# A change to a kernel

A Trainium2 kernel in raw Bass. Each change is traced through the code before it is run; then its result is given, and at the end why.

## The inputs

The reference program's inputs, by name, type and shape:

~~~text
r_users: int32 [1024]
r_items: int32 [1024]
L0_rec_user_emb: float32 [12500, 64]
L0_rec_item_emb: float32 [25000, 64]
L0_rec_rows: int32 [375000]
L0_rec_cols: int32 [375000]
L0_rec_vals: float32 [375000]
L0_rec_phi3: float32 [12500, 64]
L0_rec_phi4: float32 [64, 1000]
L0_rec_phi2: float32 [12500, 1000]
L0_rec_user_lm_T: float32 [1000, 64]
L0_rec_item_lm: float32 [25000, 64]
~~~

## The kernel

This version passes the check below. Parts that the changes do not touch are left out, as marked.

~~~python
import numpy as np
import concourse.bass as bass
from concourse import mybir
from contextlib import ExitStack
def rec_kernel(nc, r_users, r_items, user_emb, item_emb, rows, cols, vals, phi3, phi4, phi2, user_lm_T,
               item_lm, out):
    f32, f16, i32, i16 = mybir.dt.float32, mybir.dt.float16, mybir.dt.int32, mybir.dt.int16
    ALU = mybir.AluOpType
    ACT = mybir.ActivationFunctionType
    AX = mybir.AxisListType
    P = 128
    N_USERS, DIM = user_emb.shape
    N_ITEMS = item_emb.shape[0]
    N_NODES = N_USERS + N_ITEMS
    NNZ = rows.shape[0]
    BATCH = r_users.shape[0]
    M_PHI = phi2.shape[1]
    LAYERS = 3
    BLOCKS = -(-N_NODES // P)
    BUCKETS = BLOCKS + 1
    STREAMS = 5
    FULL = NNZ // P
    TAIL = NNZ - FULL * P
    SCOLS = -(-(FULL + 1) // (2 * STREAMS)) * 2
    COLS = SCOLS * STREAMS
    SBODIES = SCOLS // 2
    HALF = 8
    LOOKS = 2
    CHUNKS = -(-((COLS * P + BUCKETS * P) // P) // (2 * LOOKS * HALF)) * 2 * LOOKS * HALF
    LOOK_BODIES = CHUNKS // (2 * LOOKS * HALF)
    BODIES = CHUNKS // (2 * HALF)
    MAPCOLS = -(-CHUNKS // P)
    GROUPS = BATCH // P
    SLOTS = 2 * GROUPS
    KT = 8
    CREDIT = 1
    KS = M_PHI // KT
    tables = [nc.dram_tensor(f"table{l}", (P * BUCKETS, DIM), f32, kind="Internal").ap() for l in range(LAYERS)]
    sorted_dram = nc.dram_tensor("sorted_edges", (P * CHUNKS, 3), f32, kind="Internal").ap()
    first_dram = nc.dram_tensor("chunk_first_node", (MAPCOLS * P,), f16, kind="Internal").ap()
    nodes_dram = nc.dram_tensor("batch_nodes", (P * SLOTS,), f32, kind="Internal").ap()
    ctx = ExitStack()
    with ctx:
        def sb(name, shape, dt=f32):
            return ctx.enter_context(nc.sbuf_tensor(name, shape, dt))
        def pb(name, shape, dt=f32):
            return ctx.enter_context(nc.psum_tensor(name, shape, dt))
        def sem(name):
            return ctx.enter_context(nc.semaphore(name))
        acc = sb("acc", [P, (BUCKETS + HALF - 1) * DIM])
        raw_rows = acc[:, 0:COLS].bitcast(i32)
        raw_cols = acc[:, COLS:2 * COLS].bitcast(i32)
        raw_vals = acc[:, 2 * COLS:3 * COLS]
        scratch_i = acc[:, 3 * COLS:4 * COLS].bitcast(i32)
        hi = acc[:, 4 * COLS:5 * COLS]
        rec = sb("rec", [P, COLS, 3])
        rec_s = rec[:, :, :].rearrange("p (s c) f -> p s c f", s=STREAMS)
        srt = sb("srt", [P, CHUNKS, 3])
        phi2_g = srt[:, :, :].rearrange("p c f -> p (c f)")[:, 0:GROUPS * M_PHI].rearrange("p (g m) -> p g m", g=GROUPS)
        def carver(flat):
            at = [0]
            def carve(shape, dt=f32):
                width = int(np.prod(shape[1:]))
                words = width if dt in (f32, i32) else -(-width // 2)
                part = flat[0:shape[0], at[0]:at[0] + words]
                at[0] += words
                assert at[0] <= flat.shape[1]
                if dt != f32:
                    part = part.bitcast(dt)
                if len(shape) == 2:
                    return part
                names = "abc"[:len(shape) - 1]
                return part.rearrange(f"p ({' '.join(names)}) -> p {' '.join(names)}", **dict(zip(names, shape[1:])))
# ... lines 74 to 79 left out
        KB = 3
        BP = BUCKETS // KB
        TS = 8
        TW = CHUNKS // TS
        iota_i = sb("iota_i", [P, BUCKETS], i32)
        iota_b = sb("iota_b", [P, BUCKETS], f16)
        iota_r = sb("iota_r", [P, P])
        tmap_i = sb("tmap_i", [P, MAPCOLS], i32)
        tmap = sb("tmap", [P, MAPCOLS])
        ident = sb("ident", [P, P])
        assert CHUNKS % 8 == 0 and BUCKETS % 3 == 0
        ident_h = sb("ident_h", [P, P], f16)
        ones = sb("ones", [P, P], f16)
        below = sb("below", [P, P], f16)
        rest = sb("rest", [P, P], f16)
        onehot = for_sort([P, 2, STREAMS, BUCKETS], f16)
        picked = for_sort([P, BUCKETS])
        pos = sb("pos", [P, 2, STREAMS])
        pos_i = sb("pos_i", [P, 2, STREAMS], i32)
# ... lines 99 to 102 left out
        bucket_is = onehot[:, :, :, :].rearrange("p a s b -> p (a s b)")[:, 0:2 * KB * TW].rearrange("p (a c t) -> p a c t", a=2, c=KB)
        base = for_sort([P, STREAMS + 1, BUCKETS])
        cnt = for_sort([P, BUCKETS])
        cnt_i = for_sort([P, BUCKETS], i32)
        nch_i = for_sort([P, BUCKETS], i32)
        nch = for_sort([P, BUCKETS])
        ends = for_sort([P, BUCKETS])
        zero_b = for_sort([P, BUCKETS])
        blk = sb("blk", [P, MAPCOLS])
        first_16 = sb("first_16", [P, MAPCOLS], f16)
        ahead = sb("ahead", [1, CHUNKS], i16)
        first_d = acc[:, 0:CHUNKS]
        window = sb("window", [1, CHUNKS // HALF], i32)
        first = sb("first", [P, CHUNKS], f16)
        zero_h = sb("zero_h", [P, P], f16)
        zero_w = sb("zero_w", [P, HALF * DIM], f16)
# ... lines 119 to 121 left out
        wantedT = sb("wantedT", [BP, KB, P], f16)
        wanted_at = sb("wanted_at", [P, CHUNKS], f16)
        low = sb("low", [P, 2, HALF])
        flags = sb("flags", [P, CHUNKS], f16)
        wanted = sb("wanted", [P, BUCKETS], f16)
        wanted_8 = sb("wanted_8", [P, 2, HALF], f16)
        look_low = sb("look_low", [P, 2, HALF])
        look = for_layers([P, 2, HALF, P], f16)
        lookT = for_layers([P, 2, HALF, P], f16)
        row_base = sb("row_base", [P, 1])
        row_base_i = sb("row_base_i", [P, 1], i32)
        keys = after_layers([P, CHUNKS])
        top = after_layers([P, 8])
        valid = after_layers([P, 2, 8])
# ... lines 136 to 178 left out
        banks = [pb(f"bank{i}", [P, 512]) for i in range(8)]
        count = [banks[s][:, 0:BUCKETS] for s in range(STREAMS)]
        s_load = sem("s_load")
        s_tab0 = sem("s_tab0")
# ... lines 183 to 216 left out
        s_wanted = sem("s_wanted")
        s_look = [sem(f"s_look{h}") for h in range(2)]
        s_turned = [sem(f"s_turned{h}") for h in range(2)]
        s_lookT = [sem(f"s_lookT{h}") for h in range(2)]
        s_asked = [sem(f"s_asked{h}") for h in range(2)]
        s_flag = [sem(f"s_flag{h}") for h in range(2)]
        s_low = sem("s_low")
        s_windows = sem("s_windows")
# ... lines 225 to 228 left out
        s_wat = sem("s_wat")
        s_llow = sem("s_llow")
        s_fold = sem("s_fold")
        s_win = sem("s_win")
# ... lines 233 to 254 left out
        UR = N_USERS - U0 * P
        I0 = P - UR
        IB = (N_ITEMS - I0) // P
        IR = N_ITEMS - I0 - IB * P
        @block.sync
        def _(sp):
# ... lines 261 to 282 left out
            sp.wait_ge(s_map, 16)
            sp.dma_start(first[:, :], first_dram[0:CHUNKS].partition_broadcast(P)).then_inc(s_map, 16)
            for h in range(2):
                sp.wait_ge(s_scat[h], 16 * STREAMS * SBODIES)
# ... lines 287 to 289 left out
            for l in range(LAYERS - 1):
                sp.wait_ge(s_add, CREDIT + 2 * BODIES * (l + 1))
                sp.dma_start(tables[l + 1].rearrange("(p b) d -> p (b d)", p=P), acc[:, 0:BUCKETS * DIM]).then_inc(s_tab, 16)
            sp.dma_start(phi4_sb, phi4).then_inc(s_lmw, 16)
            sp.dma_start(ulm, user_lm_T.rearrange("(c k) d -> k c d", k=KS)).then_inc(s_lmw, 16)
# ... lines 295 to 301 left out
        def _(pool):
            pool.iota(iota_i[:, :], pattern=[[1, BUCKETS]], base=0, channel_multiplier=0).then_inc(s_const, 1)
            pool.iota(tmap_i[:, :], pattern=[[1, MAPCOLS]], base=0, channel_multiplier=MAPCOLS).then_inc(s_const, 1)
            pool.memset(ones[:, :], 1.0).then_inc(s_const, 1)
            pool.memset(ident[:, :], 0.0).then_inc(s_const, 1)
            pool.iota(row_base_i[:, :], pattern=[[0, 1]], base=0, channel_multiplier=CHUNKS).then_inc(s_const, 1)
            pool.iota(part_node_i[:, :], pattern=[[P * BP, KB]], base=0, channel_multiplier=P).then_inc(s_const, 1)
            pool.memset(zero_h[:, :], 0.0).then_inc(s_const, 1)
# ... lines 310 to 317 left out
            pool.wait_ge(s_zsrt, 16)
            with pool.Fori(0, SBODIES) as i:
                for h in range(2):
                    pool.wait_ge(s_recs[h], i + 1)
                    pool.wait_ge(s_pos[h], i + 1)
                    pool.nop(nofuse=True)
                    for s in range(STREAMS):
                        pool.indirect_dma_start(sorted_dram, bass.IndirectOffsetOnAxis(pos_out[:, h, s:s + 1], 0),
                                                rec_out[:, h, s, :], None).then_inc(s_scat[h], 16)
            pool.wait_ge(s_tab0, 112)
            for l in range(LAYERS - 1):
                if l:
                    pool.wait_ge(s_tab, 16 * l)
                with pool.Fori(0, BODIES) as k:
                    for h in range(2):
                        pool.wait_ge(s_idx[l][h], k + 1)
                        pool.nop(nofuse=True)
                        for j in range(HALF):
                            pool.indirect_dma_start(got[:, h, j, :], None, tables[l],
                                                    bass.IndirectOffsetOnAxis(idx[:, h, j:j + 1], 0))\
                                .then_inc(s_got[l][h], 16)
            pool.wait_ge(s_add, CREDIT + 2 * BODIES * (LAYERS - 1))
            for g in range(GROUPS):
                for dst, src, side in ((phi2_g, phi2, 0), (phi3_g, phi3, 0), (ilm_g, item_lm, 1)):
                    pool.indirect_dma_start(dst[:, g, :], None, src, bass.IndirectOffsetOnAxis(r_idx[:, side, g:g + 1], 0))\
                        .then_inc(s_lmg, 16)
            pool.wait_ge(s_tab, 16 * (LAYERS - 1))
            for l in range(LAYERS):
                for side in range(2):
                    for g in range(GROUPS):
                        pool.indirect_dma_start(tabs_g[:, l, side * GROUPS + g, :], None, tables[l],
                                                bass.IndirectOffsetOnAxis(t_idx[:, side, g:g + 1], 0)).then_inc(s_light, 16)
            pool.wait_ge(s_rounds, 1)
            turns = pool.value_load(rounds_i[0:1, 0:1], min_val=1, max_val=CHUNKS // 8)
            def find(r, b):
                pool.wait_ge(s_at, r + 1)
                pool.nop(nofuse=True)
                for j in range(8):
                    pool.indirect_dma_start(found[:, b, j, :], None, sorted_dram,
                                            bass.IndirectOffsetOnAxis(at_i[:, j:j + 1], 0)).then_inc(s_found, 16)
                pool.wait_ge(s_src, r + 1)
                pool.nop(nofuse=True)
                for j in range(8):
                    pool.indirect_dma_start(source[:, b, j, :], None, tables[LAYERS - 1],
                                            bass.IndirectOffsetOnAxis(src_i[:, b, j:j + 1], 0)).then_inc(s_source[b], 16)
            with pool.Fori(0, turns) as r:
                for b in range(2):
                    find(r * 2 + b, b)
        @block.scalar
        def _(act):
            act.wait_ge(s_records, 1)
            def stage_records(i, h, first):
                if not first:
                    act.wait_ge(s_scat[h], i * (16 * STREAMS))
                act.activation(rec_out[:, h, :, :], rec_s[:, :, bass.ds(i * 2 + h, 1), :].rearrange("p s c f -> p s (c f)"), ACT.Copy)\
                   .then_inc(s_recs[h], 1)
            for h in range(2):
                stage_records(0, h, True)
            with act.Fori(1, SBODIES) as i:
                for h in range(2):
                    stage_records(i, h, False)
            act.wait_ge(s_srt, 16)
            def stage_indices(l, k, h):
                act.wait_ge(s_prod[l][h], k + 1)
                here = bass.ds(k * (2 * HALF) + h * HALF, HALF)
                act.activation(idx[:, h, :], srt[:, here, 2], ACT.Copy).then_inc(s_idx[l][h], 1)
                act.activation(val[:, h, :], srt[:, here, 1], ACT.Copy).then_inc(s_val[l][h], 1)
            def look_ups(k, h):
                for n in range(LOOKS):
                    b = n % 2
                    turn = k * LOOKS + (h * (LOOKS // 2) + n // 2)
                    act.wait_ge(s_turned[b], turn + 2)
                    act.activation(wanted_8[:, b, :], wanted_at[:, bass.ds(k * (2 * LOOKS * HALF) + (h * LOOKS + n) * HALF, HALF)], ACT.Copy)
                    act.activation(lookT[:, b, :, :].rearrange("p j e -> p (j e)"), banks[2 + b][:, :].bitcast(f16), ACT.Copy)\
                       .then_inc(s_lookT[b], 1)
                    act.wait_ge(s_asked[b], turn + 1)
                    act.activation(flags[:, bass.ds(k * (2 * LOOKS * HALF) + (h * LOOKS + n) * HALF, HALF)],
                                   banks[4][:, b * HALF:(b + 1) * HALF], ACT.Copy).then_inc(s_flag[b], 1)
            act.wait_ge(s_wT, 1)
            act.activation(wantedT[:, :, :].rearrange("b c r -> b (c r)"), banks[7][0:BP, :].bitcast(f16)[:, 0:KB * P], ACT.Copy).then_inc(s_wTc, 1)
            for n in range(TS):
                act.wait_ge(s_expanded, n + 1)
                act.activation(wanted_at[:, n * TW:(n + 1) * TW], banks[5 + n % 2][:, 0:TW], ACT.Copy).then_inc(s_wat, 1)
            for l in range(LAYERS - 1):
                stage_indices(l, 0, 0)
                stage_indices(l, 0, 1)
                if l == 0:
                    with act.Fori(0, LOOK_BODIES) as k:
                        for h in range(2):
                            stage_indices(l, k + 1, h)
                            look_ups(k, h)
                with act.Fori(LOOK_BODIES if l == 0 else 0, BODIES - 1) as k:
                    for h in range(2):
                        stage_indices(l, k + 1, h)
        @block.tensor
        def _(pe):
            pe.wait_ge(s_const, 11)
            for q in range(SLOTS):
                pe.wait_ge(s_mark, q + 1)
                pe.matmul(banks[5][:, 0:BUCKETS], mark_lo[:, q % 2, :], onehot[:, 0, q % 2, :], start=(q == 0), stop=(q == SLOTS - 1))\
                  .then_inc(s_marked, 1)
            def histogram(i, h, first):
                pe.wait_ge(s_hoh[h], i + 1)
                for s in range(STREAMS):
                    last = pe.matmul(count[s], ones[:, :], onehot[:, h, s, :], start=first, stop=False, skip_group_check=True)
                last.then_inc(s_hused[h], 1)
            histogram(0, 0, True)
            histogram(0, 1, False)
            with pe.Fori(1, SBODIES) as i:
                for h in range(2):
                    histogram(i, h, False)
            pe.wait_ge(s_base, 1)
            for s in range(STREAMS):
                pe.matmul(count[s], ident[:, :], base[:, s, :], start=True, stop=False, skip_group_check=True)
            with pe.Fori(0, SBODIES) as i:
                for h in range(2):
                    pe.wait_ge(s_roh[h], i + 1)
                    for s in range(STREAMS):
                        pe.matmul(count[s], below[:, :], onehot[:, h, s, :], start=False, stop=False, skip_group_check=True)\
                          .then_inc(s_rank[h], 1)
                    for s in range(STREAMS):
                        pe.wait_ge(s_read[h], i * STREAMS + s + 1)
                        last = pe.matmul(count[s], rest[:, :], onehot[:, h, s, :], start=False, stop=False, skip_group_check=True)
                    last.then_inc(s_rused[h], 1)
            zeros_h = zero_w[:, :]
            def products(l, k, h):
                _, at = nc.values_load_multi_w_load_instructions(
                    ahead[0:1, bass.ds(k * (2 * HALF) + h * HALF, HALF)],
                    engines=[mybir.EngineType.PE], min_val=0, max_val=(HALF - 1) * DIM)
                pe.wait_ge(s_sel[l][h], k + 1)
                pe.wait_ge(s_free[l][h], k + 1)
                pe.wait_ge(s_got[l][h], k * (16 * HALF) + 16 * HALF)
                pe.matmul(banks[h][:, :], zero_h[:, :], zeros_h, start=True, stop=False, skip_group_check=True)
                for j in range(HALF):
                    last = pe.matmul(banks[h][:, bass.ds(at[j], DIM)], sel[:, h, j, :], got[:, h, j, :], start=False, stop=(j == HALF - 1), skip_group_check=True)
                last.then_inc(s_prod[l][h], 1)
            def look_ups(k, h):
                def turn_over(n):
                    b = n % 2
                    turn = k * LOOKS + (h * (LOOKS // 2) + n // 2)
                    pe.wait_ge(s_look[b], turn + 1)
                    for j in range(HALF):
                        last = pe.transpose(banks[2 + b][:, :].bitcast(f16)[:, j * P:(j + 1) * P], look[:, b, j, :], ident_h[:, :])
                    last.then_inc(s_turned[b], 1)
                def ask(n):
                    b = n % 2
                    turn = k * LOOKS + (h * (LOOKS // 2) + n // 2)
                    pe.wait_ge(s_lookT[b], turn + 1)
                    pe.wait_ge(s_flag[b], turn + 1)
                    for j in range(HALF):
                        last = pe.matmul(banks[4][:, b * HALF + j:b * HALF + j + 1], lookT[:, b, j, :], wanted_8[:, b, j:j + 1], start=True, stop=True)
                    last.then_inc(s_asked[b], 1)
                turn_over(0)
                for n in range(LOOKS):
                    if n + 1 < LOOKS:
                        turn_over(n + 1)
                    ask(n)
            pe.wait_ge(s_wanted, 1)
            for c in range(KB):
                last = pe.transpose(banks[7][0:BP, :].bitcast(f16)[:, c * P:(c + 1) * P], wanted[:, c * BP:(c + 1) * BP], ident_h[:, :])
            last.then_inc(s_wT, 1)
            pe.wait_ge(s_wTc, 1)
            for n in range(TS):
                pe.wait_ge(s_expand, n + 1)
                if n >= 2:
                    pe.wait_ge(s_wat, n - 1)
                for c in range(KB):
                    last = pe.matmul(banks[5 + n % 2][:, 0:TW], wantedT[:, c, :], bucket_is[0:BP, n % 2, c, :], start=(c == 0), stop=(c == KB - 1))
                last.then_inc(s_expanded, 1)
            pe.wait_ge(s_wat, TS)
            pe.wait_ge(s_windows, 1)
            for l in range(LAYERS - 1):
                for h in range(2):
                    pe.sem_inc(s_prod[l][h], 1)
                if l == 0:
                    for b in range(2):
                        pe.sem_inc(s_turned[b], 1)
                        pe.sem_inc(s_flag[b], 1)
                    with pe.Fori(0, LOOK_BODIES) as k:
                        for h in range(2):
                            products(l, k, h)
                            look_ups(k, h)
                with pe.Fori(LOOK_BODIES if l == 0 else 0, BODIES) as k:
                    for h in range(2):
                        products(l, k, h)
            pe.wait_ge(s_near, 2)
            pe.transpose(banks[4][0:1, 0:P], near, ident[:, :]).then_inc(s_nearT, 1)
            pe.wait_ge(s_rounds, 1)
            turns = pe.value_load(rounds_i[0:1, 0:1], min_val=1, max_val=CHUNKS // 8)
            for b in range(2):
                pe.matmul(banks[6 + b][:, :], zero_t[:, 0:P], zero_t[:, :], start=True, stop=False, skip_group_check=True)
            for i in range(2):
                pe.sem_inc(s_matched[i], 1)
            def spread(r, b):
                pe.wait_ge(s_source[b], r * (16 * 8) + 16 * 8)
                for j in range(8):
                    pe.wait_ge(s_match[j % 2], r * 8 + (b * 4 + j // 2 + 1))
                    for q in range(SLOTS):
                        last = pe.matmul(banks[6 + q // GROUPS][:, (q % GROUPS) * DIM:(q % GROUPS + 1) * DIM],
                                         match[:, j % 2, q * P:(q + 1) * P], source[:, b, j, :], start=False, stop=False, skip_group_check=True)
                    last.then_inc(s_matched[j % 2], 1)
            with pe.Fori(0, turns) as r:
                for b in range(2):
                    spread(r, b)
            pe.wait_ge(s_lmw, 32)
            for c in range(KT):
                last = pe.transpose(banks[2][0:KS, c * DIM:(c + 1) * DIM], phi4_sb[:, c * KS:(c + 1) * KS], ident[0:DIM, 0:DIM])
            last.then_inc(s_lm, 1)
            pe.wait_ge(s_lmc, 1)
            for c in range(KT):
                last = pe.matmul(banks[3][0:DIM, 0:DIM], phi4T[:, c, :], ulm[:, c, :], start=(c == 0), stop=(c == KT - 1))
            last.then_inc(s_lm, 1)
            pe.wait_ge(s_lmg, 16 * 3 * GROUPS)
            pe.wait_ge(s_lmc, 3)
            for g in range(GROUPS):
                if g:
                    pe.wait_ge(s_ftc, g)
                for c in range(4):
                    pe.transpose(banks[4][0:KS, c * P:(c + 1) * P], phi2_g[:, g, c * KS:(c + 1) * KS], ident[:, :])
                for c in range(4):
                    pe.transpose(banks[5][0:KS, c * P:(c + 1) * P], phi2_g[:, g, (c + 4) * KS:(c + 5) * KS], ident[:, :])
                pe.transpose(banks[1][0:DIM, 0:P], phi3_g[:, g, :], ident[:, :]).then_inc(s_ft, 1)
                pe.wait_ge(s_ftc, g + 1)
                for c in range(KT):
                    pe.matmul(banks[0][:, g * DIM:(g + 1) * DIM], featT[0:KS, c, :], ulm9[:, c, :], start=(c == 0), stop=False, skip_group_check=True)
                pe.matmul(banks[0][:, g * DIM:(g + 1) * DIM], featT[0:DIM, KT, :], w1[:, :], start=False, stop=True, skip_group_check=True)\
                  .then_inc(s_lm, 1)
        @block.vector
        def _(dve):
            steps = [0]
            def step(ins):
                steps[0] += 1
                ins.then_inc(s_prep, 1)
                dve.wait_ge(s_prep, steps[0])
            dve.memset(raw_rows[:, FULL:COLS], BLOCKS * P).then_inc(s_tail, 1)
            dve.memset(raw_cols[:, FULL:COLS], 0).then_inc(s_tail, 1)
            dve.memset(raw_vals[:, FULL:COLS], 0.0).then_inc(s_tail, 1)
            dve.memset(srt[:, :, :], 0.0).then_inc(s_vconst, 1)
            dve.memset(zero_b[:, :], 0.0).then_inc(s_vconst, 1)
# ... lines 557 to 559 left out
            def rstep(ins):
                n[0] += 1
                ins.then_inc(mark, 1)
                dve.wait_ge(mark, n[0])
# ... lines 564 to 572 left out
            rstep(dve.tensor_scalar(n_hi[:, :, :], n_i[:, :, :], 7, None, ALU.arith_shift_right))
            rstep(dve.scalar_tensor_tensor(t_idx[:, :, :], n_lo[:, :, :], float(BUCKETS), n_hi[:, :, :], ALU.mult, ALU.add))
            rstep(dve.tensor_copy(n_lo_f[:, :, :], n_lo[:, :, :]))
            rstep(dve.tensor_copy(n_hi_f[:, :, :], n_hi[:, :, :]))
# ... lines 577 to 591 left out
            dve.wait_ge(s_marked, SLOTS)
            step(dve.tensor_scalar(wanted[:, :], banks[5][:, 0:BUCKETS], 0.0, None, ALU.is_gt))
            dve.sem_inc(s_wanted, 1)
            dve.wait_ge(s_load, 96)
            step(dve.tensor_scalar(scratch_i, raw_rows, 7, None, ALU.arith_shift_right))
            step(dve.tensor_copy(hi, scratch_i))
            def one_hots(i, h, into):
                for s in range(STREAMS):
                    last = dve.tensor_scalar(onehot[:, h, s, :], iota_b[:, :], hi[:, bass.ds(i * 2 + (h + s * SCOLS), 1)], None, ALU.is_equal)
                last.then_inc(into[h], 1)
            for h in range(2):
                one_hots(0, h, s_hoh)
            with dve.Fori(1, SBODIES) as i:
                for h in range(2):
                    dve.wait_ge(s_hused[h], i)
# ... lines 607 to 609 left out
            step(dve.tensor_scalar(raw_rows, raw_cols, 7, None, ALU.arith_shift_right))
            step(dve.scalar_tensor_tensor(rec[:, :, 2], scratch_i, float(BUCKETS), raw_rows, ALU.mult, ALU.add))
            step(dve.tensor_copy(rec[:, :, 1], raw_vals))
            dve.sem_inc(s_records, 1)
# ... lines 614 to 627 left out
            for j in range(MAPCOLS):
                step(dve.tensor_scalar(picked[:, :], ends[:, :], tmap[:, j:j + 1], 0.0, ALU.is_le, ALU.add, accum_out=blk[:, j:j + 1]))
            step(dve.tensor_scalar(first_16[:, :], blk[:, :], float(BUCKETS - 1), float(P), ALU.min, ALU.mult))
            dve.sem_inc(s_mapo, 1)
            pchain = [0]
            def places(i, h, first, nth):
                for s in range(STREAMS):
                    dve.wait_ge(s_rank[h], i * STREAMS + s + 1)
                    if s:
                        dve.wait_ge(s_read[h], i * STREAMS + s)
                    dve.scalar_tensor_tensor(picked[:, :], iota_b[:, :], hi[:, bass.ds(i * 2 + (h + s * SCOLS), 1)], count[s],
                                             ALU.is_equal, ALU.mult, accum_out=pos[:, h, s:s + 1]).then_inc(s_read[h], 1)
                dve.wait_ge(s_read[h], i * STREAMS + STREAMS)
# ... lines 641 to 644 left out
                dve.wait_ge(s_pc, nth * 3 + 3)
                if not first:
                    dve.wait_ge(s_scat[h], i * (16 * STREAMS))
                dve.scalar_tensor_tensor(pos_out[:, h, :], pos_lo[:, h, :], float(CHUNKS), pos_hi[:, h, :], ALU.mult, ALU.add)\
                   .then_inc(s_pos[h], 1)
            one_hots(0, 0, s_roh)
            one_hots(0, 1, s_roh)
            places(0, 0, True, 0)
            dve.wait_ge(s_rused[0], 1)
            one_hots(1, 0, s_roh)
            places(0, 1, True, 1)
            dve.wait_ge(s_rused[1], 1)
            one_hots(1, 1, s_roh)
            places(1, 0, False, 2)
            with dve.Fori(2, SBODIES) as i:
                dve.wait_ge(s_rused[0], i)
                one_hots(i, 0, s_roh)
                places(i - 1, 1, False, i * 2 - 1)
                dve.wait_ge(s_rused[1], i)
                one_hots(i, 1, s_roh)
                places(i, 0, False, i * 2)
            places(SBODIES - 1, 1, False, 2 * SBODIES - 1)
            def selectors(l, k, h):
                dve.wait_ge(s_prod[l][h], k + 1)
                here = bass.ds(k * (2 * HALF) + h * HALF, HALF)
                dve.tensor_tensor(low[:, h, :], srt[:, here, 0], first[:, here], ALU.subtract).then_inc(s_low, 1)
                dve.wait_ge(s_val[l][h], k + 1)
                dve.wait_ge(s_low, k * 2 + (2 * BODIES * l + h + 1))
                for j in range(HALF):
                    last = dve.tensor_scalar(sel[:, h, j, :], iota_r[:, :], low[:, h, j:j + 1], val[:, h, j:j + 1], ALU.is_equal, ALU.mult)
                last.then_inc(s_sel[l][h], 1)
            def add_products(l, k, h):
                at = dve.value_load(window[0:1, bass.ds(k * 2 + h, 1)], min_val=0, max_val=(BUCKETS - 1) * DIM)
                dve.wait_ge(s_prod[l][h], k + 2)
                dve.wait_ge(s_add, k * 2 + (2 * BODIES * l + h + CREDIT))
                dst = acc[:, bass.ds(at, HALF * DIM)]
                dve.tensor_tensor(dst, dst, banks[h][:, :], ALU.add).then_inc(s_add, 1)
                dve.wait_ge(s_add, k * 2 + (2 * BODIES * l + h + 1 + CREDIT))
                dve.sem_inc(s_free[l][h], 1)
            def look_ups(k, h):
                for n in range(LOOKS):
                    b = n % 2
                    turn = k * LOOKS + (h * (LOOKS // 2) + n // 2)
                    here = bass.ds(k * (2 * LOOKS * HALF) + (h * LOOKS + n) * HALF, HALF)
                    dve.wait_ge(s_turned[b], turn + 1)
                    dve.tensor_tensor(look_low[:, b, :], srt[:, here, 0], first[:, here], ALU.subtract).then_inc(s_llow, 1)
                    dve.wait_ge(s_llow, k * (2 * LOOKS) + (h * LOOKS + n + 1))
                    for j in range(HALF):
                        last = dve.tensor_scalar(look[:, b, j, :], iota_b[:, 0:P], look_low[:, b, j:j + 1], None, ALU.is_equal)
                    last.then_inc(s_look[b], 1)
            dve.wait_ge(s_srt, 16)
            dve.wait_ge(s_map, 32)
            by_half = first[0:1, :].rearrange("p (n j) -> p n j", j=HALF)
            dve.tensor_tensor(first_d[0:1, :].rearrange("p (n j) -> p n j", j=HALF), by_half,
                              by_half[:, :, 0:1].to_broadcast([1, CHUNKS // HALF, HALF]), ALU.subtract).then_inc(s_win, 1)
            dve.wait_ge(s_win, 1)
            dve.tensor_scalar(ahead[:, :], first_d[0:1, :], DIM / P, None, ALU.mult).then_inc(s_win, 1)
            dve.tensor_scalar(window[:, :], by_half[:, :, 0], DIM / P, None, ALU.mult).then_inc(s_win, 1)
            dve.wait_ge(s_win, 3)
            dve.sem_inc(s_windows, 1)
            for h in range(2):
                dve.wait_ge(s_rused[h], SBODIES)
            for n in range(TS):
                if n >= 2:
                    dve.wait_ge(s_expanded, n - 1)
                for c in range(KB):
                    last = dve.tensor_scalar(bucket_is[0:BP, n % 2, c, :], first[0:BP, n * TW:(n + 1) * TW], part_node[0:BP, c:c + 1], None, ALU.is_equal)
                last.then_inc(s_expand, 1)
            dve.wait_ge(s_expanded, TS)
            for l in range(LAYERS - 1):
                if l:
                    dve.wait_ge(s_tab, 16 * l)
                dve.memset(acc[:, :], 0.0).then_inc(s_zacc, 1)
                for h in range(2):
                    dve.sem_inc(s_free[l][h], 1)
                dve.wait_ge(s_zacc, l + 1)
                if l == 0:
                    dve.sem_inc(s_add, CREDIT)
                selectors(l, 0, 0)
                selectors(l, 0, 1)
                if l == 0:
                    with dve.Fori(0, LOOK_BODIES) as k:
                        for h in range(2):
                            add_products(l, k, h)
                            selectors(l, k + 1, h)
                            look_ups(k, h)
                with dve.Fori(LOOK_BODIES if l == 0 else 0, BODIES - 1) as k:
                    for h in range(2):
                        add_products(l, k, h)
                        selectors(l, k + 1, h)
                for h in range(2):
                    add_products(l, BODIES - 1, h)
            nn = [0]
            def nstep(ins):
                nn[0] += 1
                ins.then_inc(s_near, 1)
                dve.wait_ge(s_near, nn[0])
            dve.wait_ge(s_tab, 16 * (LAYERS - 1))
            nstep(dve.memset(zero_t, 0.0))
            nstep(dve.tensor_reduce(near, flags[:, :], AX.X, ALU.add))
            dve.wait_ge(s_nearT, 1)
            nstep(dve.tensor_reduce(rounds_f[0:1, 0:1], banks[4][0:1, 0:P], AX.X, ALU.max))
            nstep(dve.tensor_scalar(rounds_f[0:1, 1:2], rounds_f[0:1, 0:1], 15.0, 16.0, ALU.add, ALU.max))
            nstep(dve.tensor_copy(rounds_i[0:1, 1:2], rounds_f[0:1, 1:2]))
            nstep(dve.tensor_scalar(rounds_i[0:1, 0:1], rounds_i[0:1, 1:2], 4, None, ALU.arith_shift_right))
            dve.sem_inc(s_rounds, 1)
            turns = dve.value_load(rounds_i[0:1, 0:1], min_val=1, max_val=CHUNKS // 8)
            chunk_no = match[:, 0:2, :].rearrange("p a n -> p (a n)")[:, 0:CHUNKS]
            nstep(dve.memset(keys, 1.0))
            nstep(dve.tensor_tensor_scan(chunk_no, keys, flags[:, :], 0.0, ALU.add, ALU.bypass) if 0 else
                  dve.tensor_tensor_scan(chunk_no, keys, zero_t[:, 0:1].to_broadcast([P, CHUNKS]), 0.0, ALU.add, ALU.add))
            nstep(dve.tensor_scalar(chunk_no, chunk_no, -1.0, float(CHUNKS + 1), ALU.mult, ALU.add))
            nstep(dve.tensor_tensor(keys, chunk_no, flags[:, :], ALU.mult))
            dve.wait_ge(s_nodes, 32)
            nstep(dve.tensor_copy(nodes, nodes_in.rearrange("p (u q) -> p q u", q=SLOTS)))
            def pick(r, b):
                STEPS = 5
                at = r * (2 * STEPS) + b * STEPS
                dve.nop(nofuse=True)
                dve.max(top, keys).then_inc(s_top, 1)
                dve.wait_ge(s_top, at + 1)
                dve.scalar_tensor_tensor(keys, keys, top[:, 7:8], keys, ALU.is_lt, ALU.mult).then_inc(s_top, 1)
                dve.tensor_scalar(valid[:, b, :], top, 0.0, None, ALU.is_gt).then_inc(s_top, 1)
                dve.tensor_scalar(at_f, top, -1.0, float(CHUNKS), ALU.mult, ALU.add).then_inc(s_top, 1)
                dve.wait_ge(s_top, at + 4)
                dve.tensor_scalar(at_i, at_f, float(CHUNKS - 1), row_base[:, :], ALU.min, ALU.add).then_inc(s_at, 1)
                dve.wait_ge(s_found, r * (2 * 16 * 8) + (b + 1) * 16 * 8)
                dve.tensor_tensor(val8[:, b, :], found[:, b, :, 1], valid[:, b, :], ALU.mult).then_inc(s_top, 1)
                dve.tensor_copy(src_i[:, b, :], found[:, b, :, 2]).then_inc(s_src, 1)
                dve.wait_ge(s_top, at + STEPS)
            def compare(r, b):
                for j in range(8):
                    dve.wait_ge(s_matched[j % 2], r * 8 + (b * 4 + j // 2 + 1))
                    dve.tensor_scalar(match[:, j % 2, :], nodes.rearrange("p q u -> p (q u)"), found[:, b, j, 0:1], val8[:, b, j:j + 1],
                                      ALU.is_equal, ALU.mult).then_inc(s_match[j % 2], 1)
            with dve.Fori(0, turns) as r:
                pick(r, 0)
                pick(r, 1)
# ... lines 783 to 806 left out
            for side in range(2):
                half = light[:, side * GROUPS:(side + 1) * GROUPS, :].rearrange("p n d -> p (n d)")
                last = dve.tensor_tensor(half, half, banks[6 + side][:, :], ALU.add)
            last.then_inc(s_lmc, 1)
            dve.wait_ge(s_lmc, 6)
            dve.tensor_tensor(user_lm[:, :, :], light[:, 0:GROUPS, :], light[:, GROUPS:2 * GROUPS, :], ALU.mult).then_inc(s_lmc, 1)
# ... lines 813 to 817 left out
_INS = ['r_users', 'r_items', 'L0_rec_user_emb', 'L0_rec_item_emb', 'L0_rec_rows', 'L0_rec_cols', 'L0_rec_vals',
        'L0_rec_phi3', 'L0_rec_phi4', 'L0_rec_phi2', 'L0_rec_user_lm_T', 'L0_rec_item_lm']
def kernel(**inputs):
    import numpy as _np
    import concourse.bacc as _bacc
    from concourse import mybir as _mybir
    from concourse.bass_utils import run_bass_kernel_spmd as _run
    nc = _bacc.Bacc("TRN2", target_bir_lowering=False, num_devices=1)
    arrays, args = {}, []
    for name in _INS:
        a = _np.ascontiguousarray(inputs[name])
        arrays[f"in_{name}"] = a
        args.append(nc.dram_tensor(f"in_{name}", a.shape, _mybir.dt.from_np(a.dtype), kind="ExternalInput").ap())
    batch = arrays["in_r_users"].shape[0]
    out = nc.dram_tensor("out_scores", (batch,), _mybir.dt.float32, kind="ExternalOutput").ap()
# ... lines 833 to 836 left out
~~~

## The check

Each version is built for the chip and then run in the instruction-level simulator with its race detector on. The run must end, and the outputs must be finite and agree with the reference within bounds. A version can fail by a data race, a semaphore race, a deadlock, NaN or inf, wrong values, a read of memory that it has not written, or a refusal by the build. The simulator fills memory that was never written with NaN and refuses most reads of bytes that still belong to an earlier tile.

## Change 1, to the kernel above

~~~diff
--- before.py
+++ after.py
@@ -25,9 +25,9 @@
     COLS = SCOLS * STREAMS
     SBODIES = SCOLS // 2
     HALF = 8
-    LOOKS = 2
-    CHUNKS = -(-((COLS * P + BUCKETS * P) // P) // (2 * LOOKS * HALF)) * 2 * LOOKS * HALF
-    LOOK_BODIES = CHUNKS // (2 * LOOKS * HALF)
+    SETS = -(-((COLS * P + BUCKETS * P) // P) // (4 * HALF)) * 2
+    CHUNKS = SETS * 2 * HALF
+    LOOK_BODIES = SETS // 2
     BODIES = CHUNKS // (2 * HALF)
     MAPCOLS = -(-CHUNKS // P)
     GROUPS = BATCH // P
@@ -382,17 +382,17 @@
                 here = bass.ds(k * (2 * HALF) + h * HALF, HALF)
                 act.activation(idx[:, h, :], srt[:, here, 2], ACT.Copy).then_inc(s_idx[l][h], 1)
                 act.activation(val[:, h, :], srt[:, here, 1], ACT.Copy).then_inc(s_val[l][h], 1)
-            def look_ups(k, h):
-                for n in range(LOOKS):
-                    b = n % 2
-                    turn = k * LOOKS + (h * (LOOKS // 2) + n // 2)
-                    act.wait_ge(s_turned[b], turn + 2)
-                    act.activation(wanted_8[:, b, :], wanted_at[:, bass.ds(k * (2 * LOOKS * HALF) + (h * LOOKS + n) * HALF, HALF)], ACT.Copy)
+            def turned(q):
+                for b in range(2):
+                    act.wait_ge(s_turned[b], q + 2)
+                    act.activation(wanted_8[:, b, :], wanted_at[:, bass.ds(q * (2 * HALF) + b * HALF, HALF)], ACT.Copy)
                     act.activation(lookT[:, b, :, :].rearrange("p j e -> p (j e)"), banks[2 + b][:, :].bitcast(f16), ACT.Copy)\
                        .then_inc(s_lookT[b], 1)
-                    act.wait_ge(s_asked[b], turn + 1)
-                    act.activation(flags[:, bass.ds(k * (2 * LOOKS * HALF) + (h * LOOKS + n) * HALF, HALF)],
-                                   banks[4][:, b * HALF:(b + 1) * HALF], ACT.Copy).then_inc(s_flag[b], 1)
+            def flagged(q):
+                for b in range(2):
+                    act.wait_ge(s_asked[b], q + 1)
+                    act.activation(flags[:, bass.ds(q * (2 * HALF) + b * HALF, HALF)], banks[4][:, b * HALF:(b + 1) * HALF], ACT.Copy)\
+                       .then_inc(s_flag[b], 1)
             act.wait_ge(s_wT, 1)
             act.activation(wantedT[:, :, :].rearrange("b c r -> b (c r)"), banks[7][0:BP, :].bitcast(f16)[:, 0:KB * P], ACT.Copy).then_inc(s_wTc, 1)
             for n in range(TS):
@@ -402,10 +402,17 @@
                 stage_indices(l, 0, 0)
                 stage_indices(l, 0, 1)
                 if l == 0:
-                    with act.Fori(0, LOOK_BODIES) as k:
+                    stage_indices(l, 1, 0)
+                    turned(0)
+                    stage_indices(l, 1, 1)
+                    flagged(0)
+                    turned(1)
+                    with act.Fori(1, LOOK_BODIES) as k:
                         for h in range(2):
                             stage_indices(l, k + 1, h)
-                            look_ups(k, h)
+                            flagged(k * 2 + (h - 1))
+                            turned(k * 2 + h)
+                    flagged(SETS - 1)
                 with act.Fori(LOOK_BODIES if l == 0 else 0, BODIES - 1) as k:
                     for h in range(2):
                         stage_indices(l, k + 1, h)
@@ -451,27 +458,19 @@
                 for j in range(HALF):
                     last = pe.matmul(banks[h][:, bass.ds(at[j], DIM)], sel[:, h, j, :], got[:, h, j, :], start=False, stop=(j == HALF - 1), skip_group_check=True)
                 last.then_inc(s_prod[l][h], 1)
-            def look_ups(k, h):
-                def turn_over(n):
-                    b = n % 2
-                    turn = k * LOOKS + (h * (LOOKS // 2) + n // 2)
-                    pe.wait_ge(s_look[b], turn + 1)
+            def turn_over(q):
+                for b in range(2):
+                    pe.wait_ge(s_look[b], q + 1)
                     for j in range(HALF):
                         last = pe.transpose(banks[2 + b][:, :].bitcast(f16)[:, j * P:(j + 1) * P], look[:, b, j, :], ident_h[:, :])
                     last.then_inc(s_turned[b], 1)
-                def ask(n):
-                    b = n % 2
-                    turn = k * LOOKS + (h * (LOOKS // 2) + n // 2)
-                    pe.wait_ge(s_lookT[b], turn + 1)
-                    pe.wait_ge(s_flag[b], turn + 1)
+            def ask(q):
+                for b in range(2):
+                    pe.wait_ge(s_lookT[b], q + 1)
+                    pe.wait_ge(s_flag[b], q + 1)
                     for j in range(HALF):
                         last = pe.matmul(banks[4][:, b * HALF + j:b * HALF + j + 1], lookT[:, b, j, :], wanted_8[:, b, j:j + 1], start=True, stop=True)
                     last.then_inc(s_asked[b], 1)
-                turn_over(0)
-                for n in range(LOOKS):
-                    if n + 1 < LOOKS:
-                        turn_over(n + 1)
-                    ask(n)
             pe.wait_ge(s_wanted, 1)
             for c in range(KB):
                 last = pe.transpose(banks[7][0:BP, :].bitcast(f16)[:, c * P:(c + 1) * P], wanted[:, c * BP:(c + 1) * BP], ident_h[:, :])
@@ -493,10 +492,17 @@
                     for b in range(2):
                         pe.sem_inc(s_turned[b], 1)
                         pe.sem_inc(s_flag[b], 1)
-                    with pe.Fori(0, LOOK_BODIES) as k:
+                    products(l, 0, 0)
+                    turn_over(0)
+                    products(l, 0, 1)
+                    ask(0)
+                    turn_over(1)
+                    with pe.Fori(1, LOOK_BODIES) as k:
                         for h in range(2):
                             products(l, k, h)
-                            look_ups(k, h)
+                            ask(k * 2 + (h - 1))
+                            turn_over(k * 2 + h)
+                    ask(SETS - 1)
                 with pe.Fori(LOOK_BODIES if l == 0 else 0, BODIES) as k:
                     for h in range(2):
                         products(l, k, h)
@@ -681,14 +687,12 @@
                 dve.tensor_tensor(dst, dst, banks[h][:, :], ALU.add).then_inc(s_add, 1)
                 dve.wait_ge(s_add, k * 2 + (2 * BODIES * l + h + 1 + CREDIT))
                 dve.sem_inc(s_free[l][h], 1)
-            def look_ups(k, h):
-                for n in range(LOOKS):
-                    b = n % 2
-                    turn = k * LOOKS + (h * (LOOKS // 2) + n // 2)
-                    here = bass.ds(k * (2 * LOOKS * HALF) + (h * LOOKS + n) * HALF, HALF)
-                    dve.wait_ge(s_turned[b], turn + 1)
+            def look_up(q):
+                for b in range(2):
+                    here = bass.ds(q * (2 * HALF) + b * HALF, HALF)
+                    dve.wait_ge(s_turned[b], q + 1)
                     dve.tensor_tensor(look_low[:, b, :], srt[:, here, 0], first[:, here], ALU.subtract).then_inc(s_llow, 1)
-                    dve.wait_ge(s_llow, k * (2 * LOOKS) + (h * LOOKS + n + 1))
+                    dve.wait_ge(s_llow, q * 2 + (b + 1))
                     for j in range(HALF):
                         last = dve.tensor_scalar(look[:, b, j, :], iota_b[:, 0:P], look_low[:, b, j:j + 1], None, ALU.is_equal)
                     last.then_inc(s_look[b], 1)
@@ -723,11 +727,17 @@
                 selectors(l, 0, 0)
                 selectors(l, 0, 1)
                 if l == 0:
-                    with dve.Fori(0, LOOK_BODIES) as k:
+                    look_up(0)
+                    with dve.Fori(0, LOOK_BODIES - 1) as k:
                         for h in range(2):
                             add_products(l, k, h)
                             selectors(l, k + 1, h)
-                            look_ups(k, h)
+                            look_up(k * 2 + (h + 1))
+                    for h in range(2):
+                        add_products(l, LOOK_BODIES - 1, h)
+                        selectors(l, LOOK_BODIES, h)
+                        if h == 0:
+                            look_up(SETS - 1)
                 with dve.Fori(LOOK_BODIES if l == 0 else 0, BODIES - 1) as k:
                     for h in range(2):
                         add_products(l, k, h)
~~~

### Trace

1. Hunks in diff order.
 - Constants: `LOOKS` goes. `SETS`, `CHUNKS` and `LOOK_BODIES` are restated.
 - ACT helpers: `look_ups` splits into `turned(q)` and `flagged(q)`. Touched: `wanted_8`, `lookT`, `flags`, banks 2, 3 and 4, `s_turned`, `s_lookT`, `s_asked`, `s_flag`.
 - ACT loop: sets 0 and 1 are peeled, and `flagged(SETS - 1)` trails.
 - PE helpers: `turn_over(q)` and `ask(q)` each cover both `b`. Touched: `look`, `lookT`, `wanted_8`, banks 2, 3 and 4, `s_look`, `s_turned`, `s_lookT`, `s_flag`, `s_asked`.
 - PE loop: peeled the same way, with `ask(SETS - 1)` at the end.
 - DVE helper: `look_up(q)` on `look_low`, `look`, `s_turned`, `s_llow`, `s_look`.
 - DVE loop: `look_up(0)` comes first, the loop stops at `LOOK_BODIES - 1`, and a tail follows.

2. Constants. With N the inner quotient, old `CHUNKS` is ceil(N/32)·32. The new one is SETS·16 = ceil(N/32)·2·16, the same number. `LOOK_BODIES` is CHUNKS/32 in both, and `BODIES` equals `SETS`. No shape moves. Every printed use of `LOOKS` is removed; left-out lines cannot be checked for it.

3. Indices. Old turn was k·2 + h and old offset k·32 + (h·2 + n)·8. With q = 2k + h the new offset is 16q + 8b, identical. `s_llow` is awaited at q·2 + b + 1, against k·4 + h·2 + n + 1 before: identical. The expression `k * 2 + (h - 1)` starts at k = 1, so its least value is 1. Scaling a shifted loop expression already occurs in `places(i - 1, ...)`, where `i * (16 * STREAMS)` is formed.

4. Are all sets covered once? On DVE, `look_up(0)`, then 2k + h + 1 for k up to LOOK_BODIES − 2 gives 1 to SETS − 2, then SETS − 1 in the tail. On PE, `turn_over` runs 0, 1, then 2 to SETS − 1, and `ask` runs 0, then 1 to SETS − 2, then SETS − 1. ACT matches PE. `products`, `add_products`, `selectors` and `stage_indices` keep their former (k, h) order, so `s_add` and `s_low` counts hold.

5. Could the new order deadlock? First trips: `products(l,0,0)` needs the first selectors, indices and gathers, all issued before any look-up wait. `look_up(0)` waits `s_turned[b]` >= 1, given by PE's `sem_inc`. `turn_over(0)` brings it to 2. ACT passes `stage_indices(l,1,0)` on product 0, then `turned(0)` on value 2. PE does `products(l,0,1)`, then `ask(0)` with `s_lookT` = 1 and the seeded `s_flag` = 1. `flagged(0)` follows. `turn_over(1)` needs `look_up(1)`, which needs add (0,0), selectors (1,0), ACT's staged value (1,0) and `s_turned` = 2, all earlier.
 Middle trip p: PE runs product p, ask p−1, turn p. DVE runs add p, selectors p+2, look-up p+1. ACT stages p+2, flags p−1, turns p. Look-up p+1 needs only turn p; product p+1 needs selectors p+1, already done. Last trip: `look_up(SETS - 1)` follows add and selectors for product SETS − 2, then turn, `turned`, `ask`, `flagged` of SETS − 1 close the chain. No cycle is found.

6. Reuse of `look` and banks 2 and 3. DVE rewrites `look[b]` for q only at `s_turned[b]` >= q + 1, meaning transpose q − 1 completed. PE overwrites bank 2 + b in `turn_over(q)` after `ask(q - 1)`, whose `pe.wait_ge(s_lookT[b], q + 1)` (argument q − 1) means ACT's read for q − 1 is finished. Closed by that wait.

7. Reuse of `lookT` and `wanted_8`. ACT rewrites them in `turned(q)` after `flagged(q - 1)`, which waited `s_asked[b]` at q for both `b`. PE's reads of set q − 1 are over. `look_up(0)` writing earlier than before is also behind `dve.wait_ge(s_expanded, TS)` and the seeded `s_turned`, which PE gives after `s_wat`, so `wanted_at` is full.

8. Bank 4. Both halves of the answers lie there: `banks[4][:, b * HALF + j:...]`, columns 0–7 for b = 0 and 8–15 for b = 1, on all 128 partitions. Does anything keep ACT's read of columns 0–7 apart from PE's write of columns 8–15?
 Old order: ACT copied `lookT[0]`, waited `s_asked[0]`, read bank 4 for b = 0, and only then copied `lookT[1]`. PE's `ask(1)` waited `s_lookT[1]`. ACT's strict FIFO therefore put the bank 4 read before the increment that let PE write the other half.
 New order for set 0: `turned(0)` copies both, so `s_lookT[0]` = `s_lookT[1]` = 1 before `flagged(0)`. PE in `ask(0)`, b = 0, does eight matmuls and raises `s_asked[0]` to 1. For b = 1 it waits `s_lookT[1]` >= 1 and `s_flag[1]` >= 1, the latter seeded by PE itself. Neither depends on ACT's read for b = 0. ACT meanwhile meets `s_asked[0]` >= 1 and reads `banks[4][:, 0:8]`.
 The two accesses have no edge between them, in one bank and all four quadrants. The page "PSUM — Partial Sum Buffer" of the Trainium skill states that two engines on one bank and quadrant at once collide even at disjoint columns, and that the hardware does not arbitrate.

9. Is the overlap real in time? PE's next eight weight loads and matmuls follow its first eight directly, while ACT starts once it sees `s_asked[0]`. If `s_lookT[1]` is already 1, both run together. ACT's copy of half 1 may arrive while PE does half 0, but it still precedes `flagged`. The same happens at each q: for b = 1, `s_flag[1]` >= q + 1 comes from `flagged(q - 1)`, not from this set's b = 0 read.

10. The opposite pair: ACT reading b = 1 of set q against PE writing b = 0 of set q + 1. `ask(q + 1)` waits `s_lookT[0]` >= q + 2, raised in `turned(q + 1)` behind all of `flagged(q)`. That pair stays ordered. By bytes alone the halves are disjoint and each is guarded by `s_asked[b]` and `s_flag[b]`, so values would be right if only bytes were compared.

11. Tail: after `flagged(SETS - 1)` ACT stages more indices, whose increments reach DVE before `flags` is reduced, and PE's later bank 4 transpose waits `s_near`. Covered.

12. Forecast: counts, coverage and liveness hold. The one fault is step 8: ACT reads bank 4 while PE may write its other half, first in set 0, since moving `lookT[1]` ahead of the first flag read removed the edge. A PSUM bank conflict is expected as the first failure. The remaining doubt is whether the detector judges by bank or by bytes.

Verdict before the run: it fails with a data race (chance of passing: 30 in 100).

### Result

The version failed with a data race.

~~~text
PsumBankConflict: PSUM bank conflict (core 0): Activation READ(bank4) and the earlier PE WRITE(bank4) both use PSUM bank 4, partitions 0-31, and nothing orders them: the earlier instruction is PE instruction #8888 and engine Activation is only synchronized with PE instructions through #8880.
Prior Instruction I-1380 :  PE Matmult out=[dt.float32@bank4_set+15:[[512, 128], [1, 1]]] in=[dt.float16@wanted_8_set+15:[[16, 128], [1, 1]], dt.float16@room_set+3968:[[10752, 128], [1, 128]]] start_tensor_calc=True stop_tensor_calc=True tile_size=(128, 128) tile_position=(0, 0)  update:S[s_asked1]++1
Current Instruction I-695 : ACT Activation wait:S[s_asked0]>=1 out=[dt.float16@flags_set:[[3232, 128], [1, 8]]] in=[dt.float32@bank4_set:[[512, 128], [1, 8]], 0, 1, 0] func=ActivationFunctionType.Copy  update:S[s_flag0]++1
~~~

## Trying a fix

Step 8 found this: Activation I-695, released by `s_asked0`, reads bank 4 while PE I-1380, instruction #8888, writes column 15; Activation is synchronized only through #8880. The read can be made to follow `s_asked1` too; waiting for both in `flagged` keeps the new order.

~~~diff
--- before.py
+++ after.py
@@ -392,4 +392,5 @@
                 for b in range(2):
                     act.wait_ge(s_asked[b], q + 1)
+                for b in range(2):
                     act.activation(flags[:, bass.ds(q * (2 * HALF) + b * HALF, HALF)], banks[4][:, b * HALF:(b + 1) * HALF], ACT.Copy)\
                        .then_inc(s_flag[b], 1)
~~~

Both asks of set q then precede either flag read, and `ask(q + 1)` stays behind both reads through `s_lookT[0]`, raised later on ACT. The added wait needs only `s_lookT[1]` from `turned(q)` and `s_flag[1]` from the seed or the previous set, so no cycle appears. Every count is unchanged. The remaining risk is a second fault in the peeled schedule that this conflict hid. Chance of passing: 88 in 100.

The patched version passed the check.

The run confirms that the conflict is gone and that no other fault follows under this check; the patched version was not run on a chip. The patch cures the fault: in `flagged` both waits now precede both reads. It gives up the overlap of ACT's half 0 read with PE's half 1 matmuls. A PE wait for `s_flag[0]` at `q + 2` before the half 1 matmuls would be another place.

## Why change 1 failed

The rule is the Trainium skill's, from its page on PSUM: two engines on one bank and quadrant must be ordered, even at disjoint columns. Before the change, ACT's queue order put the half 0 read ahead of the `lookT[1]` copy that released PE's second ask. The page measured a TensorE write against a ScalarE read raising an error, so a chip would be harmed whenever the two overlap (not run).

The trace in hindsight. Step 8 decided it. Step 9's count holds: the seed plus `flagged(q - 1)` makes `s_flag[1]` reach q + 1. Step 10's wait of q + 2 also recounts correctly, and the patched version still relies on it. The result settles step 12's doubt: the detector judges by bank and partitions, since the two column ranges it reports do not overlap. The finding on `LOOKS` in step 2 covers printed lines only.

To carry over. When a software-pipelining change batches two halves' hand-offs, check whether a wait on the second half was also ordering another engine's access to the first half's PSUM bank, and judge by bank and quadrant rather than by columns.
